# A change to a kernel

A Trainium2 kernel in raw Bass. Each change is traced through the code before it is run; then its result is given, and at the end why.

## The inputs

From the reference program:

~~~python
kernel_name = 'mk_seq_postln_d1_jaxref_r4_c0cd9e'
~~~

The reference program's inputs, by name, type and shape:

~~~text
L0_attn_x: float32 [8, 512, 256]
L0_attn_w_qkv: float32 [768, 256]
L0_attn_w_proj: float32 [256, 256]
L0_attn_q_norm_w: float32 [16]
L0_attn_k_norm_w: float32 [16]
L0_ffn_norm_weight: float32 [256]
L0_ffn_router_w: float32 [8, 256]
L0_ffn_sw1: float32 [256, 1024]
L0_ffn_sb1: float32 [1024]
L0_ffn_sw2: float32 [1024, 256]
L0_ffn_sb2: float32 [256]
L0_ffn_ew1: float32 [8, 256, 1024]
L0_ffn_eb1: float32 [8, 1024]
L0_ffn_ew2: float32 [8, 1024, 256]
L0_ffn_eb2: float32 [8, 256]
~~~

## The kernel

This version passes the check below. Parts that the changes do not touch are left out, as marked.

~~~python
from contextlib import ExitStack
import numpy as np
import concourse.bass as bass
from concourse import mybir
ALU = mybir.AluOpType
ACT = mybir.ActivationFunctionType
AX = mybir.AxisListType
F32 = mybir.dt.float32
F16 = mybir.dt.float16
BF16 = mybir.dt.bfloat16
I32 = mybir.dt.int32
U32 = mybir.dt.uint32
P = 128
NB, T, D = 8, 512, 256
NH, HD = 16, 16
NT = T // P
DC = D // P
NTOK = NB * T
# ... lines 19 to 21 left out
LN_EPS = 1e-5
FFN_EPS = 1e-8
ATT_SCALE = HD ** -0.5
WS = 16.0
# ... lines 26 to 31 left out
TT = 256
REGION = NTOK + TT
TOPK = 2
N_SHARED = NTOK // TT
N_EARLY = 6
N_LATE = N_SHARED - N_EARLY
N_ROUTED = (TOPK * NTOK) // TT + NE - 1
N_TILES = N_ROUTED + N_LATE
# ... lines 40 to 46 left out
SPARE = NE * REGION
N_ROWS = SPARE + (NE - 1) * TT
# ... lines 49 to 84 left out
UNITS = tuple(range(NPOS))
# ... lines 86 to 102 left out
CHUNKS = tuple(range(4 * LATE_E)) + tuple(range(4 * NE, N_CHUNKS))
# ... lines 104 to 107 left out
def early_order():
    pieces = [("H", 0, 0), ("H", 0, 1)]
    for m in range(1, N_EARLY):
        pieces += [("H", m, 0), ("H", m, 1), ("O", m - 1, 0), ("O", m - 1, 1)]
    return pieces + [("O", N_EARLY - 1, 0), ("O", N_EARLY - 1, 1)]
EARLY = tuple(zip(EARLY_AT, early_order()))
assert len(EARLY_AT) == 4 * N_EARLY and list(EARLY_AT) == sorted(EARLY_AT) and N_EARLY % 2 == 0
def early_due(g):
    return [piece for at, piece in EARLY if at == g]
DEEP = 6
SPREAD = ("E0", "L0 E1", "L1 E2", "L2 E3", "L3 E4", "L4 E5", "L5", "L6", "L7", "L8 L9")
assert len(SPREAD) == N_LATE
JOBS = [(int(j[1:]), None) if j[0] == "E" else (N_EARLY + int(j[1:]), N_ROUTED + int(j[1:]))
        for step in SPREAD for j in step.split()]
assert sorted(t for t, _ in JOBS) == list(range(N_SHARED))
def jobs_of(i):
    k = i - N_ROUTED
    lo = sum(len(step.split()) for step in SPREAD[:k])
# ... lines 126 to 131 stand in the diff
    return P if isinstance(h, int) and N_FULL <= 2 * h + par < N_ROUTED else TT
def landed(n):
    if not isinstance(n, int):
        return n * 32
    return 32 * min(n, N_FULL // 2) + 16 * max(n - N_FULL // 2, 0)
BANKS = {
    "ma": (("qk", QK), ("tq", TR), ("v", V)),
# ... lines 139 to 142 left out
def bank_order():
    nth = {}
    for bank, kinds in BANKS.items():
        jobs = sorted((NPOS * c + off, name, c, i) for name, offsets in kinds
                      for i, off in enumerate(offsets) if off is not None for c in range(NB))
# ... lines 148 to 152 left out
def program(nc, a, S, keep):
    with ExitStack() as ctx:
        def sb(name, shape, dt):
            return ctx.enter_context(nc.sbuf_tensor(name, shape, dt))
        def ps(name, cols):
            return ctx.enter_context(nc.psum_tensor(name, [P, cols], F32))
# ... lines 159 to 197 left out
        mhalf = keep["mhalf"]
# ... lines 199 to 232 left out
    with ExitStack() as ctx:
        def sb(name, shape, dt):
            return ctx.enter_context(nc.sbuf_tensor(name, shape, dt))
        def ps(name, cols):
            return ctx.enter_context(nc.psum_tensor(name, [P, cols], F32))
# ... lines 238 to 244 left out
        with ExitStack() as once:
            def scratch(name, shape, dt):
                return once.enter_context(nc.sbuf_tensor(name, shape, dt))
# ... lines 248 to 275 left out
        acc = [final(1).rearrange("p (j d) -> p j d", j=2) for _ in range(DEEP)]
        res = [final(1).rearrange("p (j d) -> p j d", j=2) for _ in range(DEEP)]
        ob = [final(1).rearrange("p (j d) -> p j d", j=2) for _ in range(DEEP)]
        st = sb("st", [P, DEEP, 2, 6], F32)
        mean_var = sb("mean_var", [P, DEEP, 2, 2], F32)
        var_eps = sb("var_eps", [P, DEEP, 2], F32)
        rstd = sb("rstd_f", [P, DEEP, 2], F32)
        shift = sb("shift_f", [P, DEEP, 2], F32)
        mean_neg = sb("mean_neg_f", [P, DEEP, 2], F32)
# ... lines 285 to 287 left out
        ybank = [ps(f"yb{i}", 512) for i in range(2)]
# ... lines 289 to 315 left out
        with nc.Block() as block:
            @block.sync
            def _(sp):
# ... lines 319 to 396 left out
                for e in range(NE):
                    row = sp.value_load(keep["ends"][0:1, e:e + 1], min_val=0, max_val=SPARE - TT)
                    sp.dma_start(a["xg_rows"][bass.ds(row, TT), :].rearrange("(j p) d -> p j d", p=P),
# ... lines 400 to 407 left out
                for par in range(2):
                    row = sp.value_load(tab[0:1, 1, par:par + 1], min_val=0, max_val=N_ROWS - TT)
                    sp.dma_start(xg[:, par, :, :], a["xg_rows"][bass.ds(row, TT), :].rearrange("(p j) d -> p j d", j=2)
# ... lines 411 to 418 left out
                def rest(s):
                    return a["resid"][s * TT:(s + 1) * TT, :].rearrange("(j p) d -> p j d", p=P)
                sp.wait_ge(S("y_ready"), N_EARLY)
                for u in range(2):
                    sp.wait_ge(S(f"y_stored{u}"), 16 * (N_EARLY // 2))
                for k in range(N_LATE):
                    if k >= 2:
                        sp.wait_ge(S(f"pre_stored{k % 2}"), 16 * (k // 2))
                    sp.dma_start(rs[:, k % 2], rest(N_EARLY + k)).then_inc(S(f"pre_in{k % 2}"), 16)
                    if k >= 1:
                        sp.wait_ge(S("pre_added"), k)
                        sp.dma_start(rest(N_EARLY + k - 1), rs[:, (k - 1) % 2]).then_inc(S(f"pre_stored{(k - 1) % 2}"), 16)
                sp.wait_ge(S("pre_added"), N_LATE)
                sp.dma_start(rest(N_SHARED - 1), rs[:, (N_LATE - 1) % 2]).then_inc(S(f"pre_stored{(N_LATE - 1) % 2}"), 16)
                def load_rest(n):
                    if n >= DEEP:
                        sp.wait_ge(S("routed_added"), n - DEEP + 1)
                    sp.dma_start(res[n % DEEP], rest(JOBS[n][0])).then_inc(S(f"res_in{n % DEEP}"), 16)
                def load_routed(n):
                    s = JOBS[n][0]
                    if n >= DEEP:
                        sp.wait_ge(S("routed_added"), n - DEEP + 1)
                    for k in range(TOPK):
                        row = 1 + k * NTOK + s * TT
                        sp.dma_start(yk[n % DEEP][:, k], a["y_tok"][row:row + TT, :].rearrange("(j p) d -> p j d", p=P)
                                     ).then_inc(S(f"y_in{n % DEEP}"), 16)
                def store(n):
                    s = JOBS[n][0]
                    sp.wait_ge(S("out_ready"), 2 * n + 2)
                    sp.dma_start(a["out"][s * TT:(s + 1) * TT, :].rearrange("(j p) d -> p j d", p=P), ob[n % DEEP]
                                 ).then_inc(S(f"out_stored{n % DEEP}"), 16)
                for u in range(2):
                    sp.wait_ge(S(f"pre_stored{u}"), 16 * (N_LATE // 2))
                sp.wait_ge(S("y_done"), N_EARLY + N_ROUTED)
                for n in range(DEEP):
                    load_rest(n)
                for par in range(2):
# ... lines 456 to 468 stand in the diff
                pool.memset(blank[:], 0.0).then_inc(S("tagged"), 1)
                pool.memset(mask_b[:], 0.0).then_inc(S("made"), 1)
                pool.memset(tri_h[:], 1.0).then_inc(S("made"), 1)
                pool.memset(mhalf[:], -0.5).then_inc(S("made"), 1)
                pool.iota(iota_i[:, 0, :], pattern=[[1, NE]], base=0, channel_multiplier=0).then_inc(S("made"), 1)
                pool.iota(iota_i[:, 1, :], pattern=[[REGION, NE]], base=0, channel_multiplier=0).then_inc(S("made"), 1)
                pool.memset(ones_h[:], 1.0).then_inc(S("made"), 1)
                pool.iota(io_i[:, 0:N_ROUTED], pattern=[[1, N_ROUTED]], base=0, channel_multiplier=0).then_inc(S("made"), 1)
                pool.iota(io_i[:, N_ROUTED:], pattern=[[TT, N_SHARED]], base=0, channel_multiplier=0).then_inc(S("made"), 1)
# ... lines 478 to 495 left out
                def swap(n):
# ... lines 497 to 504 left out
                    pool.tensor_tensor(r1[:, :, :, 0:hd2], q4[:, :, :, hd2:HD],
                                       stab[:, t, :, 0:hd2].unsqueeze(2).broadcast_to([P, 2, NH, hd2]),
                                       ALU.mult).then_inc(S("swap_done"), 1)
                    pool.tensor_tensor(r1[:, :, :, hd2:HD], q4[:, :, :, 0:hd2],
                                       stab[:, t, :, hd2:HD].unsqueeze(2).broadcast_to([P, 2, NH, hd2]),
                                       ALU.mult).then_inc(S("swap_done"), 1)
# ... lines 511 to 523 left out
                def norms(c, u):
# ... lines 525 to 527 left out
                    pool.tensor_tensor(v[1], v[0], mhalf[:], ALU.pow).then_inc(S("norm_steps"), 1)
                    pool.wait_ge(S("norm_steps"), 4 * k - 3)
                    pool.wait_ge(S("mean_neg"), k)
                    pool.tensor_tensor(vv[:, pair(u), 6], v[1], mv[:, pair(u), 0], ALU.mult).then_inc(S("shift_made"), 1)
                    pool.tensor_tensor(v[2], v[1], v[1], ALU.mult).then_inc(S("norm_steps"), 1)
                    pool.wait_ge(S("norm_steps"), 4 * k - 2)
                    pool.tensor_tensor(v[3], v[2], mv[:, pair(u), 1], ALU.mult).then_inc(S("norm_steps"), 1)
                    pool.wait_ge(S("norm_steps"), 4 * k - 1)
                    pool.tensor_scalar(v[4], v[3], FFN_EPS, None, ALU.add).then_inc(S("norm_steps"), 1)
                    pool.wait_ge(S("norm_steps"), 4 * k)
                    pool.tensor_tensor(v[5], v[4], mhalf[:], ALU.pow).then_inc(S("norms_ready"), 1)
                def scatter(c, t, k):
# ... lines 540 to 545 left out
                    pool.wait_ge(S("tagged"), TAGGED.index((c, t, k)) + 5)
# ... lines 547 to 555 left out
                def step(g):
# ... lines 557 to 568 left out
                    for kind, m, q in early_due(g - 1):
                        if kind == "H" and q == 1:
# ... lines 571 to 573 left out
                            pool.tensor_tensor(rs[:, m % 2], rs[:, m % 2], b2s[:].unsqueeze(1).broadcast_to([P, 2, D]),
                                               ALU.add).then_inc(S("e_biased"), 1)
                steps(step)
                def known(h, i):
                    par, slot = i % 2, i % 4
# ... lines 579 to 582 left out
                    pool.tensor_tensor(dest_f[:, par, 0:nj], xg[:, par, 0:nj, 2 * D], xg[:, par, 0:nj, 2 * D + 1], ALU.add
                                       ).then_inc(S("dest_known"), 1)
                    wait_apart(pool, S, "dest_known", h * 4 + 2 * par + 1)
                    pool.tensor_copy(dest[:, slot, 0:nj], dest_f[:, par, 0:nj]).then_inc(S("dest_known"), 1)
                def scatter_output(h, i):
                    par, slot = i % 2, i % 4
# ... lines 589 to 591 left out
                    wait_apart(pool, S, "y_ready", h * 2 + (N_EARLY + par + 1))
                    for j in range(rows_of(h, par) // P):
                        pool.indirect_dma_start(a["y_tok"], bass.IndirectOffsetOnAxis(ap=dest[:, slot, j:j + 1], axis=0),
                                                yb[:, par, j, :], None).then_inc(S(f"y_scattered{par}"), 16)
                def pre_add(k, count):
                    pool.wait_ge(S(f"pre_in{k % 2}"), count)
                    pool.tensor_tensor(rs[:, k % 2], rs[:, k % 2], b2s[:].unsqueeze(1).broadcast_to([P, 2, D]),
                                       ALU.add).then_inc(S("pre_added"), 1)
                def root(n):
                    slot = n % DEEP
                    pool.wait_ge(S("f_var"), 2 * n + 2)
                    pool.tensor_tensor(rstd[:, slot, :], var_eps[:, slot, :], mhalf[:], ALU.pow).then_inc(S("f_rstd"), 1)
                    pool.wait_ge(S("f_rstd"), n + 1)
                    pool.tensor_tensor(shift[:, slot, :], rstd[:, slot, :], mean_neg[:, slot, :], ALU.mult
                                       ).then_inc(S("f_shift"), 1)
# ... lines 607 to 615 left out
                        scatter_output(v * 4 + r // 2 - 2, r + 4)
                        if r % 4 == 3:
                            pre_add(r // 4 + 1, (v + r // 4) * 16)
                for i in range(LOOP_END, R_LAST + 1):
                    if i + 2 <= R_LAST:
                        known((i + 2) // 2, i + 2)
                    scatter_output(i // 2, i)
# ... lines 623 to 630 stand in the diff
                w = 3 * D
                act.wait_ge(S("wqkv_in"), 16)
                act.activation(wqkv[:, 0, :, :], stage[:, :, 0:w], ACT.Copy, scale=WS).then_inc(S("w_hi"), 1)
                act.wait_ge(S("xT_loaded"), 16)
                act.activation(xTh[:, 0, 0, :, :], xTf[:, :, :], ACT.Copy).then_inc(S("xT_hi"), 1)
                act.wait_ge(S("wproj_in"), 32)
                act.activation(wproj[:, 0, :, :], stage[:, :, w:w + D], ACT.Copy, scale=WS).then_inc(S("w_hi"), 1)
# ... lines 638 to 640 left out
                def exps(b, p):
# ... lines 642 to 647 left out
                    slot = slots[p % 2]
                    r = slice(2 * (u // 2), 2 * (u // 2) + 2)
                    if u in (0, 2):
                        dst, src = pp[:, r, 0:512], slot[:, :].rearrange("p (x q) -> p x q", x=2)
                    elif u in (1, 3):
                        dst, src = pp[:, r, 512:1024], slot[:, :].rearrange("p (x q) -> p x q", x=2)
                    else:
                        dst = pp[:, :, 1024:PW].rearrange("p (i x) q -> p i x q", x=2)
                        src = slot[:, :].rearrange("p (x i q) -> p i x q", x=2, i=2)
# ... lines 657 to 670 left out
                def roots(c, u):
                    k = 2 * c + u + 1
                    act.wait_ge(S("ss_done"), 2 * k)
                    flat = [x[:, pair(u), :].rearrange("p t h -> p (t h)") for x in (ssq, ms, lnv, ry)]
                    act.activation(flat[1], flat[0], ACT.Identity, bias=eps[:, 0:1], scale=1.0 / (HD * WS * WS)
                                   ).then_inc(S("ms_ready"), 1)
                    act.wait_ge(S("ms_ready"), k)
                    act.activation(flat[2], flat[1], ACT.Ln).then_inc(S("ln_done"), 1)
                    act.wait_ge(S("ln_done"), k)
                    act.activation(flat[3], flat[2], ACT.Exp, scale=-0.5).then_inc(S("ry_ready"), 1)
# ... lines 681 to 684 left out
                def early_rest(m):
                    act.wait_ge(S(f"x1_stored{m % 2}"), 16 * (m // 2 + 1))
                    act.dma_start(rs[:, m % 2], a["resid"][m * TT:(m + 1) * TT, :].rearrange("(j p) d -> p j d", p=P)
                                  ).then_inc(S(f"e_res_in{m % 2}"), 16)
                def early_hidden(m, q):
# ... lines 690 to 693 left out
                    if m >= 2:
                        act.wait_ge(S("y_done"), m - 1)
# ... lines 696 to 704 left out
                def early_step(g):
# ... lines 706 to 716 left out
                    for kind, m, q in early_due(g - 3):
                        if kind == "O" and q == 1:
                            act.wait_ge(S("y_ready"), m + 1)
# ... lines 720 to 723 left out
                def step(g):
# ... lines 725 to 737 left out
                    for c, u in due(V, g):
# ... lines 739 to 741 left out
                        act.activation(vst[:, c % 2, pair(u), :, 0:HD],
                                       ma[:, :].rearrange("p (t h d) -> p t h d", t=2, d=HD), ACT.Copy,
                                       scale=1.0 / WS).then_inc(S("ma_free"), 1)
# ... lines 745 to 764 left out
                    for k in chunk_due(g):
# ... lines 766 to 768 left out
                        act.activation(chunk_hl[:, k % 2, 0:H], chunk[k % 2], ACT.Copy, scale=WS
# ... lines 770 to 772 left out
                def load_rows(h, par):
                    row = act.value_load(tab[0:1, 1, bass.ds(h * 2 + par, 1)], min_val=0, max_val=N_ROWS - TT)
# ... lines 775 to 777 left out
                    act.dma_start(xg[:, par, 0:size // P, :],
                                  a["xg_rows"][bass.ds(row, size), :].rearrange("(p j) d -> p j d", j=size // P)
                                  ).then_inc(S(f"gathered{par}"), 16)
                def hidden(h, par, late=False):
                    i = h * 2 + par
                    e = SHARED if late else act.value_load(tab[0:1, 0, bass.ds(i, 1)], min_val=0, max_val=NE - 1)
                    m = N_EARLY + i
                    size = rows_of(h, par)
                    act.wait_ge(S("h_lo"), m * 2)
                    act.wait_ge(S("y_done"), m - 1)
                    for c in range(HC):
# ... lines 789 to 791 left out
                        act.activation(hf[:, c, 0:size], hb[c // 2][:, (c % 2) * TT:(c % 2) * TT + size], ACT.Relu,
                                       bias=bias, scale=1.0 / WS).then_inc(S("relu_done"), 1)
# ... lines 794 to 797 left out
                    if not isinstance(h, int) and late or isinstance(h, int) and N_ROUTED <= i + 2 < N_TILES:
                        row = (i + 2 + N_EARLY - N_ROUTED) * P
                        act.dma_start(xgT[:, par].rearrange("p k t -> p (k t)"), a["xnT_rows"][bass.ds(row, P), :]
# ... lines 801 to 804 left out
                def step(h, par, i):
                    if i is None or i + 3 <= R_LAST:
                        load_rows(h + 1 + par, 1 - par)
                    hidden(h + par, 1 - par, i == R_LAST)
                def split(h, par):
                    k = h * 2 + (par + 4 * LATE_E - 2)
                    wait_apart(act, S, f"chunk_in{par}", h * 16 + 16 * (len(CHUNKS) // 2))
                    wait_apart(act, S, "chunk_lo", h * 2 + (par + len(CHUNKS) - 2))
                    act.activation(split_w(k, 0), raw_w(k), ACT.Copy, scale=WS).then_inc(S("chunk_hi"), 1)
                routed_split(act, step, split)
                def finish(n):
                    slot = n % DEEP
                    act.wait_ge(S("f_shift"), n + 1)
# ... lines 818 to 823 stand in the diff
                    if i + 1 < N_TILES:
                        hidden((i + 1) // 2, (i + 1) % 2, True)
                    if i > N_ROUTED:
                        for n in jobs_of(i - 1):
                            finish(n)
                for n in jobs_of(N_TILES - 1):
                    finish(n)
            @block.vector
            def _(dve):
# ... lines 833 to 842 left out
                def low(k, dst, lo, hi, scale):
                    dve.wait_ge(S("w_hi"), k + 1)
                    dve.scalar_tensor_tensor(dst[:, 1, :, :], stage[:, :, lo:hi], scale, dst[:, 0, :, :],
                                             ALU.mult, ALU.subtract).then_inc(S("w_lo"), 1)
                low(0, wqkv, 0, w, WS)
# ... lines 848 to 850 left out
                for qk in range(2):
                    for half in range(2):
                        here = slice(half * hd2, half * hd2 + hd2)
                        other = slice(hd2 - half * hd2, HD - half * hd2)
                        wb = nw[:, qk, here].unsqueeze(1).broadcast_to([P, NT, hd2])
                        wo = nw[:, qk, other].unsqueeze(1).broadcast_to([P, NT, hd2])
                        dve.scalar_tensor_tensor(ctab[:, :, qk, here], trig[:, :, 0, :], 1.0 / WS, wb,
                                                 ALU.mult, ALU.mult).then_inc(S("rope_made"), 1)
                        dve.scalar_tensor_tensor(stab[:, :, qk, here], trig[:, :, 1, :], (2 * half - 1) / WS, wo,
                                                 ALU.mult, ALU.mult).then_inc(S("rope_made"), 1)
                dve.wait_ge(S("rope_made"), 8)
                low(1, wproj, w, w + D, WS)
# ... lines 863 to 867 left out
                def rope(c, t):
                    n = 4 * c + t
                    dve.wait_ge(S("qk_copied"), n + 1)
                    dve.tensor_tensor(rot[:].rearrange("p (k h d) -> p k h d", k=2, d=HD),
                                      qk_raw[:, n % 2, :].rearrange("p (k h d) -> p k h d", k=2, d=HD),
                                      ctab[:, t].unsqueeze(2).broadcast_to([P, 2, NH, HD]), ALU.mult
# ... lines 874 to 877 left out
                    dve.tensor_reduce(ssq[:, t, :], sq[:].rearrange("p (h d) -> p h d", d=HD), AX.X, ALU.add
# ... lines 879 to 884 left out
                def refined(c, u):
                    k = 2 * c + u + 1
                    dve.wait_ge(S("ry_ready"), k)
                    flat = [x[:, pair(u), :].rearrange("p t h -> p (t h)") for x in (ms, ry, rn)]
# ... lines 889 to 898 left out
                def nat_low(c, t):
                    n = 4 * c + t
                    dve.wait_ge(S("nat_hi"), n + 1)
                    half = nat[:, n % 2].rearrange("p k h d -> p (k h) d")
                    then(dve.tensor_tensor(half[:, :, HD:2 * HD], qn[:, n % 2, :].rearrange("p (h d) -> p h d", d=HD),
                                           half[:, :, 0:HD], ALU.subtract), "nat_lo", n + 1)
                def averaged(c, t):
# ... lines 906 to 909 left out
                    dve.tensor_tensor(an[:, t % 2, :].rearrange("p (h d) -> p h d", d=HD), o3[:, :, 0:HD],
                                      rcp[:, t, :].unsqueeze(2).broadcast_to([P, NH, HD]),
                                      ALU.mult).then_inc(S(free), 1)
# ... lines 913 to 918 left out
                def added(c, u):
# ... lines 920 to 923 left out
                    dve.scalar_tensor_tensor(y0[:, pair(u), :].rearrange("p t d -> p (t d)"), mb[:, :], 1.0 / WS,
                                             xin[:, pair(u), :].rearrange("p t d -> p (t d)"),
                                             ALU.mult, ALU.add).then_inc(S("mb_free"), 1)
# ... lines 927 to 1014 left out
                    dve.tensor_tensor(keep["ends"][:], n, base, ALU.add).then_inc(S("ends_ready"), 1)
# ... lines 1016 to 1072 left out
                def early_out(m):
                    dve.wait_ge(S("y_done"), m + 1)
# ... lines 1075 to 1077 left out
                    dve.scalar_tensor_tensor(yb[:, m % 2], ybank[m % 2][:, :].rearrange("p (j d) -> p j d", j=2), 1.0 / WS,
                                             rs[:, m % 2], ALU.mult, ALU.add).then_inc(S("y_ready"), 1)
                def step(g):
# ... lines 1081 to 1126 left out
                    for k in chunk_due(g - 1):
                        dve.wait_ge(S("chunk_hi"), k + 1)
                        dve.scalar_tensor_tensor(chunk_hl[:, k % 2, H:2 * H], chunk[k % 2], WS, chunk_hl[:, k % 2, 0:H],
                                                 ALU.mult, ALU.subtract).then_inc(S("chunk_lo"), 1)
                steps(step)
                def then_apart(ins, name, count):
                    ins.then_inc(S(name), 1)
                    wait_apart(dve, S, name, count)
                def split_hidden(h, par):
                    m = N_EARLY + h * 2 + par
                    for half in range(2):
                        cs = slice(half * HC // 2, (half + 1) * HC // 2)
                        size = rows_of(h, par)
                        dve.wait_ge(S("h_hi"), m * 2 + half + 1)
                        dve.tensor_tensor(hh[:, par, 1, cs, 0:size], hf[:, cs, 0:size], hh[:, par, 0, cs, 0:size],
                                          ALU.subtract).then_inc(S("h_lo"), 1)
                def output(h, par):
                    i = h * 2 + par
                    dve.wait_ge(S("y_done"), N_EARLY + i + 1)
                    if isinstance(h, int) and h == 0:
                        dve.wait_ge(S(f"y_stored{par}"), N_EARLY // 2 * 16)
# ... lines 1148 to 1151 left out
                    dve.scalar_tensor_tensor(yb[:, par, 0:nj], ybank[par][:, 0:nj * D].rearrange("p (j d) -> p j d", j=nj), 1.0 / WS,
                                             b2bc[:, bass.ds(e * D, D)].unsqueeze(1).broadcast_to([P, nj, D]),
                                             ALU.mult, ALU.add).then_inc(S("y_ready"), 1)
                def started(n):
                    i, slot = JOBS[n][1], n % DEEP
                    dve.wait_ge(S(f"res_in{slot}"), 16 * (n // DEEP + 1))
                    if n >= DEEP:
                        dve.wait_ge(S("out_ready"), 2 * (n - DEEP + 1))
                    dve.wait_ge(S("y_done"), N_EARLY + i + 1)
                    dve.scalar_tensor_tensor(acc[slot], ybank[i % 2][:, :].rearrange("p (j d) -> p j d", j=2), 1.0 / WS,
                                             res[slot], ALU.mult, ALU.add).then_inc(S("y_ready"), 1)
                def add_routed(n, base):
                    s, slot = JOBS[n][0], n % DEEP
                    dve.wait_ge(S(f"y_in{slot}"), (n // DEEP + 1) * (TOPK * 16))
                    dve.wait_ge(S(f"res_in{slot}"), 16 * (n // DEEP + 1))
                    if base is acc:
                        dve.wait_ge(S("y_ready"), N_EARLY + JOBS[n][1] + 1)
                    elif n >= DEEP:
                        dve.wait_ge(S("out_ready"), 2 * (n - DEEP + 1))
                    for k in range(TOPK):
                        for j in range(2):
                            col = s * 2 * TOPK + j * TOPK + k
# ... lines 1174 to 1187 stand in the diff
                        dve.bn_stats(st[:, slot, j, :], acc[slot][:, j, :]).then_inc(S("f_st"), 1)
                    for j in range(2):
                        wait_apart(dve, S, "f_st", n * 2 + 1 + j)
                        dve.bn_aggr(mean_var[:, slot, j, :], st[:, slot, j, :]).then_inc(S("f_mv"), 1)
                    dve.wait_ge(S("f_mv"), n * 2 + 2)
                    dve.tensor_scalar(mean_neg[:, slot, :], mean_var[:, slot, :, 0], -1.0, None, ALU.mult
                                      ).then_inc(S("f_var"), 1)
                    dve.tensor_scalar(var_eps[:, slot, :], mean_var[:, slot, :, 1], LN_EPS, None, ALU.add).then_inc(S("f_var"), 1)
                def step(h, par, i):
                    if i is None or i + 2 <= R_LAST:
# ... lines 1198 to 1202 left out
                def split(h, par):
                    k = h * 2 + (par + 4 * LATE_E - 2)
                    wait_apart(dve, S, "chunk_hi", h * 2 + (par + len(CHUNKS) - 1))
                    dve.scalar_tensor_tensor(split_w(k, 1), raw_w(k), WS, split_w(k, 0), ALU.mult, ALU.subtract
                                             ).then_inc(S("experts_in"), 4)
                    wait_apart(dve, S, "experts_in", h * 8 + (4 * par + 16 * LATE_E - 4))
                    dve.sem_inc(S("chunk_lo"), 1)
                routed_split(dve, step, split)
                for i in range(N_ROUTED, N_TILES):
                    if i + 1 < N_TILES:
# ... lines 1213 to 1222 stand in the diff
            def _(pe):
                pe.wait_ge(S("w_lo"), 1)
                pe.wait_ge(S("const_ready"), 2)
                pieces = [(x, y, c) for c in range(DC) for x, y in ((0, 0), (0, 1), (1, 0))]
                def scores(b, p):
                    g, u = p // 5, p % 5
                    par = b % 2
# ... lines 1230 to 1232 left out
                    slot = slots[p % 2]
# ... lines 1234 to 1239 left out
                    for n, (pr, j, col) in enumerate(jobs):
                        for x in range(2):
                            rows = slice(64 * x, 64 * x + 64)
                            pe.matmul(slot[:, 512 * x + col:512 * x + col + T - P * j],
                                      stk[rows, par, 1, pr, P * j:P * j + P],
                                      stk[rows, par, 0, pr, P * j:T], start=(n == 0), stop=False, skip_group_check=True)
                    for x in range(2):
                        out = slot[:, 512 * x:512 * x + 512][:, diag[1]]
# ... lines 1248 to 1251 left out
                        last = pe.matmul(out, ident_b[:], mask_b[:, 0:diag[0], :], start=False, stop=True, skip_group_check=True)
                    last.then_inc(S("unit_ready"), 1)
                def attended(c, g):
# ... lines 1255 to 1260 left out
                    for j in range(NT):
                        for r in range(4):
                            last = pe.matmul(pv_bank[32 * r:32 * r + 32, P * j:T],
# ... lines 1264 to 1266 left out
                    last.then_inc(S("pv_done"), 1)
                def product(out, c, t, cols):
                    for n, (x, y, k) in enumerate(pieces):
                        last = pe.matmul(out, xTh[:, c % 2, x, k, P * t:P * t + P], wqkv[:, y, k, cols],
                                         start=(n == 0), stop=(n == len(pieces) - 1))
                    return last
                def stacked(c, t):
# ... lines 1274 to 1276 left out
                    for i in range(8):
                        last = pe.transpose(ma[:, 64 * i:64 * i + 64].bitcast(F16),
                                            nat[:, n % 2, 0, 2 * i:2 * i + 2, :].rearrange("p h d -> p (h d)"), ident_h[:])
                    last.then_inc(S("tq_done"), 1)
                    if NTH["tk", c, t]:
                        pe.wait_ge(S("mc_free"), NTH["tk", c, t])
                    for i in range(8):
                        last = pe.transpose(mc[:, 64 * i:64 * i + 64].bitcast(F16),
                                            nat[:, n % 2, 1, 2 * i:2 * i + 2, :].rearrange("p h d -> p (h d)"), ident_h[:])
                    last.then_inc(S("tk_done"), 1)
                def rows_turned(bank, rows, u):
                    for j in range(2):
                        for k in range(4):
                            i = 64 * (4 * j + k)
                            last = pe.transpose(bank[:, i:i + 64].bitcast(F16),
                                                rows[:, 2 * u + j, P * k:P * k + P], ident_h[:])
                    return last
                def counted():
                    pe.wait_ge(S("msum_done"), NB + 1)
                    pe.wait_ge(S("mc_free"), NTH["rank", NB - 1, 0] + 1)
                    for s in range(NT):
                        last = pe.matmul(mc[:, 64:64 + NE], ones_h[:], msum[:, s, :], start=(s == 0), stop=(s == NT - 1))
                    last.then_inc(S("counted"), 1)
                PIECES = ((0, 0), (0, 1), (1, 0))
                def early_hidden(m, q):
# ... lines 1302 to 1306 left out
                    for hc in range(q * HC // 2, (q + 1) * HC // 2):
# ... lines 1308 to 1310 left out
                        for c in range(DC):
                            for x, w in PIECES:
                                col = c * 2 * CH + w * CH + hc * P
                                last = pe.matmul(hb[hc // 2][:, (hc % 2) * TT:(hc % 2) * TT + TT],
# ... lines 1315 to 1317 left out
                        if hc % 2:
                            last.then_inc(S("h_done"), 1)
                def turn_rows(h, par):
# ... lines 1321 to 1328 left out
                    for k in range(4):
                        for j in range(rows_of(h, par) // P):
                            c = (2 * k + j) * 64
                            last = pe.transpose(tr[par][:, c:c + 64].bitcast(F16), xg[:, par, j, P * k:P * k + P], ident[:])
                    last.then_inc(S("tr_done"), 1)
                def early_output(m, j):
# ... lines 1335 to 1343 left out
                    for hc in range(HC):
                        for x, w in PIECES:
                            col = (DC + hc * D // CH) * 2 * CH + w * CH + hc * D % CH
                            last = pe.matmul(ybank[m % 2][:, j * D:(j + 1) * D], hh[:, m % 2, x, hc, P * j:P * j + P],
# ... lines 1348 to 1351 left out
                def step(g):
# ... lines 1353 to 1366 left out
                    for c, u in due(V, g):
                        pe.wait_ge(S("ma_free"), NTH["v", c, u])
                        for j in range(2):
                            last = product(ma[:, j * D:(j + 1) * D], c, 2 * u + j, slice(2 * D, 3 * D))
                        last.then_inc(S("v_done"), 1)
                    for c, t in due(NAT, g):
# ... lines 1373 to 1375 left out
                        for q in range(4):
                            last = pe.transpose(mb[:, P * q:P * q + P], raw[:, c % 2, q, P * t:P * t + P], ident_f[:])
                        last.then_inc(S("nat_done"), 1)
# ... lines 1379 to 1382 left out
                    for c, u in due(PROJ, g):
# ... lines 1384 to 1386 left out
                        for j in range(2):
                            for n, (x, y, k) in enumerate(pieces):
                                last = pe.matmul(mb[:, j * D:(j + 1) * D], aT[:, u, j, x * DC + k, :], wproj[:, y, k, :],
                                                 start=(n == 0), stop=(n == len(pieces) - 1))
                        last.then_inc(S("proj_done"), 1)
# ... lines 1392 to 1395 left out
                    for c, _ in due(LG, g):
                        pe.wait_ge(S("mc_free"), max(NTH["lg", c, 0], NTH["xn", c, 1] + 1))
                        four = [(x, y, k) for k in range(DC) for x in range(2) for y in range(2)]
                        for t in range(NT):
                            for n, (x, y, k) in enumerate(four):
                                last = pe.matmul(mc[:, t * NE:(t + 1) * NE], xnT[:, t // 2, x * DC + k, t % 2, :], wrout[:, y, k, :],
                                                 start=(n == 0), stop=(n == len(four) - 1))
                        last.then_inc(S("lg_done"), 1)
                    for c, _ in due(RANK, g):
# ... lines 1405 to 1412 left out
                        for i in range(NT):
                            last = pe.matmul(mc[:, 0:NT * NE].rearrange("p (t e) -> p t e", e=NE), ones_h[:],
                                             msum[:, i, :].unsqueeze(1).broadcast_to([P, NT, NE]),
                                             start=False, stop=(i == NT - 1), skip_group_check=True)
                        last.then_inc(S("rank_done"), 1)
                    if g == TABLE:
                        counted()
                    for kind, m, q in early_due(g):
                        if kind == "H":
                            early_hidden(m, q)
                        else:
                            if m == N_EARLY - 1 and q == 1:
# ... lines 1425 to 1428 left out
                def weights(e, chunk, w, col, n):
                    if e is None:
                        return wts_s[:, chunk * 2 * CH + w * CH + col:chunk * 2 * CH + w * CH + col + n]
                    return wts[:, bass.ds(e * EW + (chunk * 2 * CH + w * CH + col), n)]
                def hidden(h, par, late=False):
                    i = h * 2 + par
                    size = rows_of(h, par)
                    if late:
                        e = None
                        pe.wait_ge(S(f"x_in{par}"), (h - first(par) + N_EARLY // 2 + 1) * 16)
# ... lines 1439 to 1442 left out
                    for hc in range(HC):
                        if hc % 2 == 0:
                            pe.wait_ge(S("relu_done"), (N_EARLY + i - 1) * HC + hc + 2)
                        n = 0
                        for c in range(DC):
                            for x, w in PIECES:
                                last = pe.matmul(hb[hc // 2][:, (hc % 2) * TT:(hc % 2) * TT + size],
                                                 weights(e, c, w, hc * P, P), xgT[:, par, x * DC + c, 0:size],
                                                 start=(n == 0), stop=(n == 5))
                                n += 1
                        if hc % 2:
                            last.then_inc(S("h_done"), 1)
                def output(h, par, late=False):
                    i = h * 2 + par
                    e = None if late else pe.value_load(tab[0:1, 0, bass.ds(i, 1)], min_val=0, max_val=NE - 1)
                    pe.wait_ge(S("h_lo"), (N_EARLY + i + 1) * 2)
                    pe.wait_ge(S("y_ready"), N_EARLY + i - 1)
                    for j in range(rows_of(h, par) // P):
                        n = 0
                        for hc in range(HC):
                            for x, w in PIECES:
                                last = pe.matmul(ybank[par][:, j * D:(j + 1) * D],
                                                 hh[:, par, x, hc, P * j:P * j + P],
# ... lines 1466 to 1471 stand in the diff
                    if i is None or i + 2 <= R_LAST:
                        turn_rows(h + 1, par)
                    hidden(h + par, 1 - par, i == R_LAST)
                    output(h, par)
                routed_tiles(pe, step)
                hidden(first(0), 0, True)
                output(first(1), 1, True)
                with pe.Fori(first(0), N_TILES // 2) as h:
# ... lines 1480 to 1483 left out
                output(N_TILES // 2, 0, True)
assert (LOOP_END - 4) % 8 == 0 and N_ROUTED % 2 == 1 and N_LATE % 2 == 0
def layer(nc, a):
    with ExitStack() as ctx:
        named = {}
        def S(name):
            if name not in named:
                named[name] = ctx.enter_context(nc.semaphore(name))
            return named[name]
        keep = {
            "slots": ctx.enter_context(nc.sbuf_tensor("keep_slots", [P, 2 * NTILE], F32)),
            "weights": ctx.enter_context(nc.sbuf_tensor("keep_weights", [P, 2 * NTILE], F32)),
            "msum": ctx.enter_context(nc.sbuf_tensor("keep_msum", [P, NT, NE], F16)),
            "tab": ctx.enter_context(nc.sbuf_tensor("keep_tab", [1, 2, N_ROUTED], I32)),
            "ends": ctx.enter_context(nc.sbuf_tensor("keep_ends", [1, NE], I32)),
            "mhalf": ctx.enter_context(nc.sbuf_tensor("keep_mhalf", [P, 2], F32)),
            "ident": ctx.enter_context(nc.sbuf_tensor("keep_ident", [P, P], F16)),
# ... lines 1501 to 1536 left out
~~~

## The check

Each version is built for the chip and then run in the instruction-level simulator with its race detector on. The run must end, and the outputs must be finite and agree with the reference within bounds. A version can fail by a data race, a semaphore race, a deadlock, NaN or inf, wrong values, a read of memory that it has not written, or a refusal by the build. The simulator fills memory that was never written with NaN and refuses most reads of bytes that still belong to an earlier tile. The race detector takes semaphore waits and drains, with what follows from them, as order. Queue order serves between TensorE's matmuls and transposes, except in the row-tile case below; on another engine it does not order a compute instruction's write after an earlier compute instruction's read, whatever the distance. It also counts as data races, when nothing orders them, two engines on one PSUM bank and 32-partition quadrant, reads included; two matmuls from different row tiles of one tiling mode into one bank and quadrant; and two Pool instructions in which different Q7 cores both read or both write the same 16 partitions, the cores being counted from each operand's start partition. A wait on an engine's compute instruction covers its earlier compute instructions. Most reads of SBUF or PSUM bytes last written under another tensor's name are refused, padding included.

## Change 1, to the kernel above

~~~diff
--- before.py
+++ after.py
@@ -126,6 +126,7 @@
     return range(lo, lo + len(SPREAD[k].split()))
 def job_of(i):
     return [t for _, t in JOBS].index(i)
+ADDED = tuple(range(N_SHARED - 2)) + (N_SHARED - 1, N_SHARED - 2)
 def first(par):
     return (N_ROUTED + 1 - par) // 2
 def rows_of(h, par):
@@ -456,13 +457,19 @@
                     sp.wait_ge(S(f"y_scattered{par}"), landed((N_ROUTED + 1 - par) // 2))
                 for n in range(DEEP):
                     load_routed(n)
-                for n in range(N_SHARED):
+                for n in range(N_SHARED - 1):
                     store(n)
                     if n + DEEP < N_SHARED:
                         load_rest(n + DEEP)
                         load_routed(n + DEEP)
+                n = N_SHARED - 1
+                for j in range(2):
+                    row = JOBS[n][0] * TT + j * P
+                    sp.wait_ge(S("out_ready"), 2 * n + 1 + j)
+                    sp.dma_start(a["out"][row:row + P, :], ob[n % DEEP][:, j, :]).then_inc(S(f"out_stored{n % DEEP}"), 16)
                 for n in range(DEEP):
-                    sp.wait_ge(S(f"out_stored{n}"), 16 * len(range(n, N_SHARED, DEEP)))
+                    halves = n == (N_SHARED - 1) % DEEP
+                    sp.wait_ge(S(f"out_stored{n}"), 16 * (len(range(n, N_SHARED, DEEP)) + halves))
             @block.gpsimd
             def _(pool):
                 pool.memset(ident_f[:], 0.0).then_inc(S("made"), 1)
@@ -623,8 +630,17 @@
                     k = (i - LOOP_END) // 3 + (LOOP_END - 4) // 4 + 1
                     if (i - LOOP_END) % 3 == 0 and k < N_LATE:
                         pre_add(k, 16 * (k // 2 + 1))
-                for n in range(N_SHARED):
+                for n in range(N_SHARED - 1):
                     root(n)
+                n = N_SHARED - 1
+                slot = n % DEEP
+                for j in range(2):
+                    pool.wait_ge(S("f_var"), 2 * n + 2 + 2 * j)
+                    pool.tensor_tensor(rstd[:, slot, j:j + 1], var_eps[:, slot, j:j + 1], mhalf[:, 0:1], ALU.pow
+                                       ).then_inc(S("f_rstd"), 1)
+                    pool.wait_ge(S("f_rstd"), n + 1 + j)
+                    pool.tensor_tensor(shift[:, slot, j:j + 1], rstd[:, slot, j:j + 1], mean_neg[:, slot, j:j + 1], ALU.mult
+                                       ).then_inc(S("f_shift"), 1)
             @block.scalar
             def _(act):
                 nc.scalar.preload_act_table_set("natural_log_exp_and_others")
@@ -818,6 +834,8 @@
                     if n >= DEEP:
                         act.wait_ge(S(f"out_stored{slot}"), 16 * (n // DEEP))
                     for j in range(2):
+                        if n == N_SHARED - 1:
+                            act.wait_ge(S("f_shift"), n + 1 + j)
                         act.activation(ob[slot][:, j, :], acc[slot][:, j, :], ACT.Identity, bias=shift[:, slot, j:j + 1],
                                        scale=rstd[:, slot, j:j + 1]).then_inc(S("out_ready"), 1)
                 for i in range(N_ROUTED, N_TILES):
@@ -1174,14 +1192,21 @@
                             dve.scalar_tensor_tensor(acc[slot][:, j, :], yk[slot][:, k, j, :], keep["weights"][:, col:col + 1],
                                                      (base if k == 0 else acc)[slot][:, j, :],
                                                      ALU.mult, ALU.add).then_inc(S("weighted"), 1)
-                        dve.wait_ge(S("weighted"), n * 4 + 2 + 2 * k)
+                        dve.wait_ge(S("weighted"), ADDED.index(n) * 4 + 2 + 2 * k)
                     dve.sem_inc(S("routed_added"), 1)
-                def finish_add(n):
+                def closed(n):
                     i, slot = JOBS[n][1], n % DEEP
-                    dve.wait_ge(S("y_done"), N_EARLY + i + 1)
-                    flat = acc[slot].rearrange("p j d -> p (j d)")
-                    then_apart(dve.scalar_tensor_tensor(flat, ybank[i % 2][:, :], 1.0 / WS, flat, ALU.mult, ALU.add),
-                               "y_ready", N_EARLY + i + 1)
+                    for j in range(2):
+                        dve.wait_ge(S("y_done"), N_EARLY + i + 1 + j)
+                        half = acc[slot][:, j, :]
+                        then_apart(dve.scalar_tensor_tensor(half, ybank[i % 2][:, j * D:(j + 1) * D], 1.0 / WS, half,
+                                                            ALU.mult, ALU.add), "y_ready", N_EARLY + i + 1 + j)
+                        then_apart(dve.bn_stats(st[:, slot, j, :], half), "f_st", n * 2 + 1 + j)
+                        then_apart(dve.bn_aggr(mean_var[:, slot, j, :], st[:, slot, j, :]), "f_mv", n * 2 + 1 + j)
+                        dve.tensor_scalar(mean_neg[:, slot, j:j + 1], mean_var[:, slot, j, 0:1], -1.0, None, ALU.mult
+                                          ).then_inc(S("f_var"), 1)
+                        dve.tensor_scalar(var_eps[:, slot, j:j + 1], mean_var[:, slot, j, 1:2], LN_EPS, None, ALU.add
+                                          ).then_inc(S("f_var"), 1)
                 def measured(n):
                     slot = n % DEEP
                     for j in range(2):
@@ -1213,10 +1238,13 @@
                         split_hidden((i + 1) // 2, (i + 1) % 2)
                     last = job_of(N_TILES - 1)
                     for n in jobs_of(i):
-                        add_routed(n, acc if JOBS[n][1] is not None and n != last else res)
                         if n == last:
-                            finish_add(n)
+                            closed(n)
+                            continue
+                        add_routed(n, acc if JOBS[n][1] is not None else res)
                         measured(n)
+                    if i == N_TILES - 2:
+                        add_routed(last, res)
                     if i < N_TILES - 1:
                         started(job_of(i))
             @block.tensor
@@ -1466,6 +1494,8 @@
                                                  weights(e, DC + hc * D // CH, w, hc * D % CH, D),
                                                  start=(n == 0), stop=(n == 3 * HC - 1))
                                 n += 1
+                        if isinstance(h, int) and i == N_TILES - 1 and j == 0:
+                            last.then_inc(S("y_done"), 1)
                     last.then_inc(S("y_done"), 1)
                 hidden(0, 0)
                 def step(h, par, i):
~~~

### Trace

1. The diff, hunk by hunk.
- Hunk 1 adds `ADDED`, the order of `add_routed` calls: 0..13, 15, 14.
- Hunk 2 (SP): the store of job 15 becomes two DMAs of P rows, waiting on `out_ready` 31 and 32; the final `out_stored` count of one slot grows by 16.
- Hunk 3 (Pool): `root(15)` becomes two per-`j` pairs on `rstd`, `shift`, `var_eps`, `mean_neg`; semaphores `f_var`, `f_rstd`, `f_shift`.
- Hunk 4 (ACT): `finish(15)` gains a `f_shift` wait per `j`.
- Hunk 5 (DVE): the `weighted` wait uses `ADDED.index(n)`; `finish_add` is replaced by `closed`, which reads `ybank[i % 2]` half by half, waiting on `y_done`.
- Hunk 6 (DVE): `add_routed(15, res)` moves to the end of trip `i == N_TILES - 2`; `measured(15)` is dropped in favour of `closed(15)`.
- Hunk 7 (PE): an extra `y_done` increment after the `j == 0` group of the last tile's output matmuls.

2. Constants. NTOK = 4096, N_SHARED = 16, N_LATE = 10, DEEP = 6. Write R = N_ROUTED (NE is left out; R is asserted odd). N_TILES = R + 10 is odd, so the last tile i = R + 9 is even and uses `ybank[0]`. JOBS in order: n = 0 E0, 1 L0, 2 E1, 3 L1, 4 E2, 5 L2, 6 E3, 7 L3, 8 E4, 9 L4, 10 E5, 11 L5, 12 L6, 13 L7, 14 L8, 15 L9. `jobs_of(R+8)` = {13}, `jobs_of(R+9)` = {14, 15}, `last` = 15, slot 15 % 6 = 3.

3. Does `ADDED` match the real call order? Trip R+8: `add_routed(13)`, `measured(13)`, `add_routed(15, res)`, `started(14)`. Trip R+9: `add_routed(14, acc)`, `measured(14)`, `closed(15)`. The order is 0..13, 15, 14. Each call adds 4 to `weighted`. Job 15 has index 14 and waits for 58, 60; job 14 has index 15 and waits for 62, 64. Both match the running count.

4. Can the early `add_routed(15, res)` deadlock? It needs `y_in3` ≥ 96, `res_in3` ≥ 48 and `out_ready` ≥ 2·(15−6+1) = 20. SP issues `load_rest(15)` and `load_routed(15)` after `store(9)`, which needs `out_ready` 20, and they wait on `routed_added` ≥ 10. `finish(9)` runs in ACT's trip R+6 and depends only on `measured(9)`, which DVE issued in trip R+5. None of it depends on later DVE work, so no cycle forms. The `out_ready` 20 wait also orders the write of `acc[3]` after ACT's read in `finish(9)`. The largest `routed_added` wait is 10, below the point of reordering, so SP's reuse of slots is unaffected.

5. The counts for job 15.
- `y_ready`: `started(14)` brings it to N_EARLY+R+9; `closed` waits for N_EARLY+R+10 and +11 after its two increments. Consistent.
- `f_st`, `f_mv`: 30 after `measured(14)`; `closed` waits for 31 then 32.
- `f_var`: 30 after job 14, 32 after `j = 0`, 34 after `j = 1`. Pool waits for 2·15+2+2j = 32, 34.
- `f_rstd`: 15 after `root(14)`; waits 16, 17. `f_shift` reaches 16, 17; ACT waits for n+1+j = 16, 17.
- `out_ready`: 31, 32; SP waits for 2n+1+j = 31, 32.
- `out_stored3`: jobs 3, 9 and two halves of 15 give 64; the wait is 16·(3+1) = 64. Two DMAs share this semaphore in flight, and only the full 64 is waited on after them. ACT's wait of 32 in `finish(15)` precedes both halves through `out_ready`.
All of these waits can be met and name the intended instruction.

6. The output rows. `row = 15·256 + j·128` gives 3840 and 3968, with `ob[3][:, j, :]`, the same mapping as `"(j p) d -> p j d"`. The store of half 0 reads `ob[3][:, 0, :]` while ACT writes `ob[3][:, 1, :]`: different SBUF bytes. The last rows end at 4096, inside `out`.

7. New operands on Pool. `mhalf[:, 0:1]` comes from `pool.memset(mhalf[:], -0.5)`, shape [P, 2]. All operands are SBUF, start at partition 0, and are fp32 at element-aligned offsets. Pool reads column 0 of `var_eps`/`mean_neg` after `f_var` 32, and DVE then writes column 1: disjoint bytes. The operands are legal and written before use.

8. Is the extra `y_done` increment emitted, and is it legal? The final call is `output(N_TILES // 2, 0, True)`: `h` is an int, i = 2·((N_TILES−1)/2) = N_TILES − 1. `rows_of` gives TT since `2*h+par < N_ROUTED` is false, so j runs 0, 1. The increment lands on the last matmul of j = 0; the outer increment lands on the last matmul of j = 1, a different instruction. `y_done` is N_EARLY+R+9 before this tile, +10 after j = 0, +11 after j = 1. Earlier waits (`started(14)` at +9) keep their meaning.

9. What does DVE's first read in `closed` overlap with? `ybank = [ps(f"yb{i}", 512) for i in range(2)]` with F32: 512 × 4 B = 2048 B per partition, one bank, all 128 partitions. PE writes `ybank[par][:, j * D:(j + 1) * D]`: j = 0 bytes 0..1023, j = 1 bytes 1024..2047 of the same bank, all four quadrants. PE's waits in `output` (`h_lo`, `y_ready`) stand before the `for j` loop; the printed loop has none between j = 0 and j = 1. DVE: `dve.wait_ge(S("y_done"), N_EARLY + i + 1 + j)` at j = 0 is N_EARLY+R+10, met by the last j = 0 matmul. It then reads `ybank[0][:, 0:256]`. The 3·HC matmuls of j = 1 come after that increment and wait on nothing from DVE.

10. Does an earlier DVE wait cover the j = 1 group? Before `closed(15)` DVE waits on `y_done` at most +9, on `y_in`/`res_in` from SP (whose `y_done` wait is N_EARLY+R), on `out_ready` ≤ 20, and on `h_hi` from ACT, which follows hidden matmuls issued before this output. None follows the j = 1 group. The removed `finish_add` waited for the single increment at the end of both groups, and that order is what the change gives up. The Trainium skill, page "PSUM — Partial Sum Buffer", states that two engines on one bank and quadrant collide even at disjoint columns, and that guarding goes by bank, not by address. The check counts exactly this pair. The DVE read of columns 0..255 and the PE writes of columns 256..511 are unordered in both directions: a PSUM bank conflict.

11. The second read, j = 1, waits for +11, the last matmul of the tile, and is ordered. The j = 1 `start` clears written-bits, not data, so the values of half 0 survive in the simulator; wrong values are not the first symptom.

12. Weighing. Steps 3 to 8 close: no deadlock, no miscounted semaphore, no illegal operand. The one fault is in steps 9 and 10, and the missing order is structural, present on every schedule. The forecast is that the build succeeds and the race detector reports a data race on the bank of `ybank[0]` between DVE's first `scalar_tensor_tensor` in `closed(15)` and PE's j = 1 output matmuls of the last tile.

Verdict before the run: it fails with a data race (chance of passing: 4 in 100).

### Result

The version failed with a data race.

~~~text
PsumBankConflict: PSUM bank conflict (core 0): DVE READ(yb0) and the earlier PE WRITE(yb0) both use PSUM bank 4, partitions 0-31, and nothing orders them: the earlier instruction is PE instruction #8536 and engine DVE is only synchronized with PE instructions through #8512.
Prior Instruction I-19438 :  PE Matmult out=[dt.float32@yb0_set+256:[[512, 128], [1, 256]]] in=[dt.float16@wts_s_set+6912:[[8192, 128], [1, 256]], dt.float16@hh_set+3968:[[8192, 128], [1, 128]]] start_tensor_calc=False stop_tensor_calc=True tile_size=(128, 128) tile_position=(0, 0)  update:S[y_done]++1
Current Instruction I-8329 : DVE TensorScalarPtr wait:S[y_done]>=55 out=[dt.float32@wts_set+7680:[[32768, 128], [1, 256]]] in=[dt.float32@yb0_set:[[512, 128], [1, 256]], 0.0625, dt.float32@wts_set+7680:[[32768, 128], [1, 256]]] op0=AluOpType.mult reverse0=False op1=AluOpType.add reverse1=False apply_transpose=False is_tensor_scalar_addr=False is_scalar_tensor_tensor=True is_tensor_tensor_scan=False negate_second_output=False  update:S[y_ready]++1
~~~

## Trying a fix

Steps 9 and 10 found this fault. DVE waits for `y_done` 55 and reads `yb0` columns 0..255; PE #8536, the last matmul at `yb0_set+256`, is beyond synchronized #8512. Half 1 needs the other bank, once `started(14)` has read it; waiting for both halves would undo the split.

~~~diff
--- before.py
+++ after.py
@@ -1200,5 +1200,5 @@
                         dve.wait_ge(S("y_done"), N_EARLY + i + 1 + j)
                         half = acc[slot][:, j, :]
-                        then_apart(dve.scalar_tensor_tensor(half, ybank[i % 2][:, j * D:(j + 1) * D], 1.0 / WS, half,
+                        then_apart(dve.scalar_tensor_tensor(half, ybank[(i + j) % 2][:, j * D:(j + 1) * D], 1.0 / WS, half,
                                                             ALU.mult, ALU.add), "y_ready", N_EARLY + i + 1 + j)
                         then_apart(dve.bn_stats(st[:, slot, j, :], half), "f_st", n * 2 + 1 + j)
@@ -1487,8 +1487,12 @@
                     pe.wait_ge(S("y_ready"), N_EARLY + i - 1)
                     for j in range(rows_of(h, par) // P):
+                        bank = ybank[par]
+                        if isinstance(h, int) and i == N_TILES - 1 and j == 1:
+                            pe.wait_ge(S("y_ready"), N_EARLY + i)
+                            bank = ybank[1 - par]
                         n = 0
                         for hc in range(HC):
                             for x, w in PIECES:
-                                last = pe.matmul(ybank[par][:, j * D:(j + 1) * D],
+                                last = pe.matmul(bank[:, j * D:(j + 1) * D],
                                                  hh[:, par, x, hc, P * j:P * j + P],
                                                  weights(e, DC + hc * D // CH, w, hc * D % CH, D),
~~~

DVE now reads half 0 from `yb0` while PE fills half 1 in `yb1`. The new PE wait equals the `y_ready` count after `started(14)`, the last earlier reader of `yb1`; that job needs only the preceding tile's `y_done`, so no cycle forms. No increment is added and no PSUM is allocated. The remaining risk is a fault hidden behind the first, in the half-wise finish or the stores, whose counts agree in steps 3 to 8. Chance of passing: 88 in 100.

The patched version passed the check.

The pass confirms that using both banks removes the conflict and that the counts close. The patch cures the fault, though it was not run on a chip, and keeps the split. It gives up only the freedom of the `j = 1` group to start before `started(14)` has read `ybank[1]`. The forecast's "needs only the preceding tile's `y_done`" is false: `started(14)` also waits for `res_in2` ≥ 48 and `out_ready` ≥ 18. Neither depends on the last tile's output, and the pass shows that no cycle forms.

## Why change 1 failed

The rule, on which the check and the Trainium skill page "PSUM — Partial Sum Buffer" agree: two engines on one bank and quadrant must be ordered, even at disjoint columns. By that page a chip is harmed too: an overlap raises a collision error and the reader mostly gets wrong data (not run). Before the change, `finish_add` waited for an increment that only the matmul ending both groups raised.

The trace in hindsight. Steps 9 and 10 decided it. The wait of 55 equals N_EARLY+R+10, so R = 39.

Step 4 is false in "depends only on `measured(9)`": `finish(9)` also waits for `out_stored3` ≥ 16, and `hidden` for tile R+7 stands before it on ACT with waits on `h_lo` and `y_done`. The finding of no cycle holds, since the patched version keeps those lines and passed.

Step 8's `y_done` count rested on left-out lines, the `pe.Fori` body among them; the message confirms it. Step 10's `h_hi` claim rested on left-out ACT lines. The trace named no second fault, and the run of the patched version showed none.

To carry over. When a change adds an early semaphore increment so that another engine can read part of a PSUM tensor before PE has finished the rest, check whether the remaining matmuls write the same bank and quadrant; disjoint columns do not separate them. If the later group moves to another bank, check that it is ordered after the last earlier access that another engine makes to that bank.
